# A change to a kernel

A Trainium2 kernel in raw Bass. Each change is traced through the code before it is run; then its result is given, and at the end why.

## The inputs

From the reference program:

~~~python
kernel_name = 'mk_vit_tower_postln_d1_tok_img768_r4_7d75a7'
~~~

The reference program's inputs, by name, type and shape:

~~~text
x: float32 [64, 3, 224, 224]
L0_tok_cls_token: float32 [1, 1, 192]
L0_tok_W: float32 [192, 6912]
L0_tok_b: float32 [192]
L0_attn_W_attn: float32 [192, 576]
L0_attn_b_attn: float32 [576]
L0_attn_W_proj: float32 [192, 192]
L0_attn_b_proj: float32 [192]
L0_ffn_ln1_g: float32 [192]
L0_ffn_ln1_b: float32 [192]
L0_ffn_qkv_w: float32 [576, 192]
L0_ffn_proj_w: float32 [192, 192]
L0_ffn_proj_b: float32 [192]
L0_ffn_ln2_g: float32 [192]
L0_ffn_ln2_b: float32 [192]
L0_ffn_gate_w: float32 [8, 192]
L0_ffn_gate_b: float32 [8]
L0_ffn_w1: float32 [8, 768, 192]
L0_ffn_b1: float32 [8, 768]
L0_ffn_w2: float32 [8, 192, 768]
L0_ffn_b2: float32 [8, 192]
~~~

## The kernel

This version passes the check below. Parts that the changes do not touch are left out, as marked.

~~~python
from contextlib import ExitStack
import numpy as np
import concourse.bass as bass
from concourse import mybir
F32 = mybir.dt.float32
I32 = mybir.dt.int32
ALU = mybir.AluOpType
ACT = mybir.ActivationFunctionType
AX_X = mybir.AxisListType.X
P = 128
BATCH, CHANNELS, SIDE = 64, 3, 224
IMGS = BATCH * CHANNELS
# ... lines 13 to 19 left out
DIM = 192
# ... lines 21 to 29 left out
KH = DIM // 2
# ... lines 31 to 38 left out
EXPERTS, HIDDEN, TOPK = 8, 768, 2
HT = HIDDEN // P
REST = DIM - P
W1_COLS = HIDDEN + HIDDEN // 2 + HT
TT = -(-TOKENS // P)
TPAD = TT * P
TC = 3 * P
NC = TT // 3
# ... lines 47 to 49 left out
def constants():
# ... lines 51 to 94 left out
    return {"dft": dft, "rank_row": np.ascontiguousarray(rank_row), "swaps": swaps, "rank": rank, "causal": causal, "spread": spread, "own_v": own_v, "identity": np.eye(P, dtype=np.float32),
# ... lines 96 to 99 left out
            "before": (n[:, None] < n[None, :]).astype(np.float32), "all_ones": np.ones((P, P), np.float32),
# ... lines 101 to 108 left out
def pipeline(eng, step, first, loops, end):
    for t in range(first):
        step(t, t)
    for start, stop, unroll in loops:
        with eng.Fori(start // unroll, stop // unroll) as body:
            for j in range(unroll):
                step(body * unroll + j, start + j)
        first = stop
    for t in range(first, end):
        step(t, t)
# ... lines 119 to 135 left out
def spectrum(nc, ctx, sem, xh, table, dft_in, power, w_tok, wt, wt_in, load_constants):
    sb = lambda name, shape, dt=F32: ctx.enter_context(nc.sbuf_tensor(name, shape, dt))
# ... lines 138 to 163 left out
    def program_sync(sp):
# ... lines 165 to 177 left out
        all_but_one, last_row = slice(0, FREQ - 1), slice(FREQ - 1, FREQ)
# ... lines 179 to 207 left out
    def program_pool(pool):
        def fold_group(g, j):
            pool.wait_ge(img_in[j % Y_RING], g // Y_RING * 16 + 16)
            at_least(pool, dft1_done, (g - FOLD_RING + 1) * UPG)
            pool.tensor_tensor(fold[:, j % FOLD_RING, 0], img[:, j % Y_RING, 0], img[:, j % Y_RING, 1], ALU.add
                               ).then_inc(fold_done, 1)
        def sum_group(g, j):
            pool.wait_ge(sq_done, UPG * (g + 1))
            at_least(pool, root_done, g - SS_RING + 1)
            for s in range(2):
                last = pool.tensor_tensor(ss[:, j % SS_RING, s], uv[:, j % UV_RING, s, :, 0:FREQ],
                                          uv[:, j % UV_RING, 1 - s, :, FREQ:PAIR], ALU.add)
            last.then_inc(ss_done, UPG)
        def step(t, j):
# ... lines 222 to 226 left out
        pipeline(pool, step, BODY_G, [(BODY_G, GROUPS, BODY_G)], GROUPS + SUM_LAG)
    def program_tensor(pe):
        pe.wait_ge(dft_in_s, 16)
        def first_dft(u, j):
# ... lines 231 to 234 left out
            for i in range(2):
                for chunk in range(2):
                    for part in range(2):
                        x0 = ((j % UPG) * 2 + i) * SIDE + chunk * HALF
                        col = chunk * PAIR + part * FREQ
                        last = pe.matmul(ps1[0:HALF, j % 2, i, col:col + FREQ],
                                         fold[:, j // UPG % FOLD_RING, part, x0:x0 + HALF],
                                         dft[:, part * FREQ:(part + 1) * FREQ], start=True, stop=True)
            last.then_inc(dft1_done, 1)
        def second_dft(u, j):
# ... lines 245 to 249 left out
            for part in range(2):
                last = pe.matmul(out[:, :, part * FREQ:(part + 1) * FREQ], dft[:, FREQ:PAIR],
                                 src[:, 1, :, (1 - part) * FREQ:(2 - part) * FREQ], start=True, stop=True)
            last.then_inc(dft2_done, 1)
        def step(t, j):
# ... lines 255 to 258 left out
        pipeline(pe, step, BODY_U, [(BODY_U, UNITS, BODY_U)], UNITS + S2_LAG)
    def program_scalar(act):
# ... lines 261 to 283 left out
        def step(t, j):
# ... lines 285 to 293 left out
        pipeline(act, step, BODY_U, [(BODY_U, UNITS, BODY_U)], UNITS + RT)
    def program_vector(dve):
        def fold_columns(u, j):
# ... lines 297 to 299 left out
            for part, op in ((0, ALU.add), (1, ALU.subtract)):
                last = dve.tensor_tensor(folded[:, j % A_RING, part], near, far[:, j % 2], op)
            last.then_inc(folded_done, 1)
        def fold_odd(g, j):
            dve.wait_ge(img_in[j % Y_RING], g // Y_RING * 16 + 16)
            at_least(dve, dft1_done, (g - FOLD_RING + 1) * UPG)
            dve.tensor_tensor(fold[:, j % FOLD_RING, 1], img[:, j % Y_RING, 0], img[:, j % Y_RING, 1], ALU.subtract
                              ).then_inc(odd_fold, 1)
        def combine(u, j):
# ... lines 309 to 313 left out
            for part, op in ((0, ALU.subtract), (1, ALU.add)):
                last = dve.tensor_tensor(uv[:, j // UPG % UV_RING, part, i0:i0 + 2, :], even, odd[:, j % 2], op)
            last.then_inc(uv_done, 1)
        ODD = S2_LAG
        def step(t, j):
# ... lines 319 to 325 left out
        pipeline(dve, step, BODY_U, [(BODY_U, UNITS - BODY_U, BODY_U)], UNITS + ODD)
    return program_sync, program_pool, program_tensor, program_scalar, program_vector, stored, root_done
def tokens_of_rings(nc, ctx, sem, rank_row, swaps, index_in, a, table, raw, wt, wt_in, x_all, spare, W, xT, spectrum_done):
    ps = W["psum"]
    sb = lambda name, shape, dt=F32: ctx.enter_context(nc.sbuf_tensor(name, shape, dt))
# ... lines 331 to 361 left out
    def by_pairs(eng, step):
        def pair(q, jq):
            for chunk in range(CHUNKS):
                step(q * CHUNKS + chunk, jq * CHUNKS + chunk, q)
        pipeline(eng, pair, 2, [(2, PAIRS, 2)], PAIRS)
    FINISH_AT, TURN_AT, COPY_AT, PROJECT_AT, K_AT, Q_AT, CLS_TURN_AT = 2, 3, 5, 6, 7, 8, 3
    def program_sync(sp):
        spectrum_done(sp)
        for dst, src in ((ring_pos[:, :, :], a["ring_pos"]), (b_tok[:, :], a["b_tok"].to_broadcast([P, DIM])),
                         (cls[:, :], a["cls"].to_broadcast([BATCH, DIM])),
                         (cls_pos[:, :], a["cls_pos"].to_broadcast([BATCH, DIM]))):
# ... lines 373 to 377 left out
        ones = a["all_ones"].rearrange("(h p) n -> h (p n)", h=2)[:, 0:xT.shape[2]]
# ... lines 379 to 386 left out
    def program_pool(pool):
# ... lines 388 to 396 left out
        def step(n, j):
# ... lines 398 to 409 left out
        for n in range(STEPS):
            step(n, n)
# ... lines 412 to 415 left out
    def program_tensor(pe):
# ... lines 417 to 440 left out
        def step(n, j, pair):
# ... lines 442 to 458 left out
        for n in range(STEPS):
            step(n, n, n // CHUNKS)
        turn(PAIRS, PAIRS)
        busy_work(pe, W, ps[:, 7, :], 1)
        project(PAIRS, PAIRS)
        busy_work(pe, W, ps[:, 7, :], 3)
    def program_scalar(act):
        def batch_copies(b, j):
# ... lines 467 to 472 left out
            part = ps[0:KH, 2, 0:2 * P].rearrange("p (h n) -> p h n", h=2)[:, :, 0:n]
            act.activation(lanes_at(first, count), part.rearrange("p h (s b) -> p h s b", b=BATCH), ACT.Copy)
            at_least(act, batch_mm, b)
            act.activation(batchT[0:KH, j % 2, :, 0:n], part, ACT.Copy).then_inc(batch_set, 1)
        def batch_q(b, j):
# ... lines 478 to 481 left out
            part = ps[0:KH, 3, 0:2 * P].rearrange("p (h n) -> p h n", h=2)[:, :, 0:n]
            act.activation(by_position(q_all, first, count), part.rearrange("p h (s b) -> p h s b", b=BATCH), ACT.Copy
# ... lines 484 to 491 left out
        def step(n, j, pair):
# ... lines 493 to 509 left out
        by_pairs(act, step)
        batch_copies(PAIRS, PAIRS)
        batch_q(PAIRS, PAIRS)
    def program_vector(dve):
# ... lines 514 to 517 left out
        dve.tensor_tensor(cls[:, :], cls[:, :], cls_pos[:, :], ALU.add).then_inc(cls_set, 1)
        dve.tensor_tensor(ring_pos[:, :, :], ring_pos[:, :, :], b_tok[:, None, :].to_broadcast([P, BINS // 2, DIM]),
                          ALU.add).then_inc(adds_set, 1)
        dve.wait_ge(adds_set, 1)
        def finish(q, j):
            dve.wait_ge(points_used, (q + 1) * CHUNKS)
            dve.tensor_tensor(tok[:, bass.ds(q, 1), :], ps[:, j % 2, None, 0:DIM], ring_pos[:, bass.ds(q, 1), :], ALU.add
                              ).then_inc(tok_out, 1)
        def batch_k(b, h):
# ... lines 527 to 530 left out
            part = ps[0:KH, 4, h * P:h * P + n].rearrange("p (s b) -> p s b", b=BATCH)
            dve.tensor_tensor(by_position(k_own[:, h], first, count),
                              part[:, None, :, :].to_broadcast([KH, HPH, count, BATCH]),
                              W["own"][:, :, None, None].to_broadcast([KH, HPH, count, BATCH]), ALU.mult).then_inc(k_out, 1)
        def join_ends(t):
            at_least(dve, patch_stored[t % 2], t // 2 * 16)
            for e in range(2):
                dve.wait_ge(ends_scaled_done, 2 * t + e + 1)
                dve.scalar_tensor_tensor(
# ... lines 540 to 543 left out
                    op0=ALU.mult, op1=ALU.add).then_inc(patch_done, 1)
        def step(n, j, pair):
            if isinstance(n, int) and j == PATCH_AT:
                for t in range(PATCHES):
                    join_ends(t)
            dve.wait_ge(scaled_done, n + 1)
            at_least(dve, points_used, n - SWAPPED + 1)
            for half in range(2):
                kept = rows[:, j % RING, half, :].rearrange("p (d b) -> p d b", b=BATCH)
                other = scaled[:, j % SCALED, half, :].rearrange("p (d b) -> p d b", b=BATCH)
                last = dve.scalar_tensor_tensor(out=points[:, j % SWAPPED].rearrange("p c s h b -> p (c s) h b")[:, :, half, :],
                                                in0=kept, scalar=swaps[:, 1, bass.ds(2 * n + half, 1)], in1=other,
                                                op0=ALU.mult, op1=ALU.add)
            last.then_inc(points_done, 1)
            q, chunk = j // CHUNKS, j % CHUNKS
            if q >= 1 and chunk == FINISH_AT:
                finish(pair - 1, q - 1)
            for h in range(2):
                if chunk == K_AT + h:
                    batch_k(pair, h)
        by_pairs(dve, step)
        finish(PAIRS - 1, PAIRS - 1)
        for h in range(2):
            batch_k(PAIRS, h)
    def done(eng):
        eng.wait_ge(cls_stored, 16)
# ... lines 570 to 575 stand in the diff
        pe.matmul(wide, W["identity"], W["all_ones"][:, None, :].to_broadcast([P, 4, P]), start=True, stop=True)
class Chain:
    def __init__(self, eng, sem, per):
        self.eng, self.sem, self.per = eng, sem, per
    def begin(self, item):
        self.base, self.n = item * self.per, 0
    def did(self, ins):
        self.n += 1
        return ins.then_inc(self.sem, 1)
    def wait(self):
        self.eng.wait_ge(self.sem, self.base + self.n)
    def end(self):
        assert self.n == self.per, self.n
def attention_buffers(sb, space):
    sizes = [AUNITS // 2 * UI * DIM, 2 * 2 * DIM, 4 * 2 * HEADS * SEQ, 2 * LANES * P, 2 * 2 * DIM]
    at = [sum(sizes[:n]) for n in range(6)]
    v_half = lambda buf: buf.rearrange("p (u r g e) -> p u r g e", u=AUNITS // 2, g=2, r=LANES)
    return {
        "v_own": [v_half(space[0:HS, at[0]:at[1]]), v_half(sb("v_own", [HS, sizes[0]])[:])],
        "v": space[:, at[1]:at[2]].rearrange("p (r n) -> p r n", r=2),
        "s": space[:, at[2]:at[3]].rearrange("p (r h t) -> p r h t", r=4, t=SEQ),
        "pT": space[0:HS, at[3]:at[4]].rearrange("p (r n) -> p r n", r=2),
        "o": space[:, at[4]:at[5]].rearrange("p (r h d) -> p r h d", r=2, d=HEAD),
# ... lines 599 to 605 left out
def inverse_root(pool, W, var, sem, done_before):
    pool.tensor_scalar(var, var, EPS, None, ALU.add).then_inc(sem, 1)
    pool.wait_ge(sem, done_before + 1)
    pool.tensor_tensor(var, var, W["minus_half"][:, :, None].to_broadcast([P, var.shape[1], 1]), ALU.pow
# ... lines 610 to 612 left out
        last = dve.bn_stats(st[:, t, :], x[:, t, :])
# ... lines 614 to 616 left out
        last = dve.bn_aggr(mv[:, t, :], st[:, t, :])
    last.then_inc(sem, 1)
def normalise(dve, c, x, mv, out, powed, sem):
    dve.wait_ge(powed, 2 * (c + 1))
    for t in range(c * 3, c * 3 + 3):
        last = dve.tensor_scalar(out[:, t, :], x[:, t, :], mv[:, t, 0:1], mv[:, t, 1:2], ALU.subtract, ALU.mult)
    last.then_inc(sem, 1)
def attention(sem, name, W, B, layer, raw, x_all, ready):
    S = lambda n: sem(f"{name}_{n}")
    psum = W["psum"]
# ... lines 627 to 632 left out
    SCORE_BANK, TURN_BANK, VALUE_BANK, V_BANK, BACK_BANK, OWN_BANK = 0, 1, 2, 3, 3, 4
    X_BANK, QK_BANK, OUT_BANK = 4, (6, 7, 1, 2), 4
    raw_in = [S(f"raw_in{c}") for c in range(NC)] if not L1 else None
    x_tr, xT_done, qk_mm, q_act, k_dve = [S(n) if L1 else None for n in ("x_tr", "xT", "qk_mm", "q_act", "k_dve")]
    v_mm, v_out, own_mm, v_done = S("v_mm"), S("v_out"), S("own_mm"), S("v_done")
    t_tr, tT_done, twice = [S(n) if L1 else None for n in ("t_tr", "tT", "twice")]
    stat0, pow0 = [S(n) if not L1 else None for n in ("stat0", "pow0")]
    xin_done = W["xin_done"]
    sc_mm, maxed, less, exped, summed = S("sc"), S("maxed"), S("less"), S("exp"), S("sum")
    p_tr, pT_done, av, o_done, o_tr, oT_done = S("p_tr"), S("pT"), S("av"), S("o"), S("o_tr"), S("oT")
    proj, z_done, stat1, pow1, normed = S("proj"), S("z"), S("stat1"), S("pow1"), S("normed")
    lanes = xT[0:KH].rearrange("p h (b s) -> p h b s", s=LANE)
    def images_of(c):
        first, last = [min(BATCH, n * TC // SEQ) for n in (c, c + 1)]
        return first, BATCH if c == NC - 1 else last
# ... lines 648 to 656 left out
    def qk_complete(eng):
        if L1:
            eng.wait_ge(q_act, NC * 2)
            eng.wait_ge(k_dve, NC * 2)
# ... lines 661 to 677 left out
    def program_sync(sp):
        if not L1:
            ready(sp)
            for c in range(NC):
# ... lines 682 to 684 left out
            sp.dma_start(x_all[0:TAIL, TT - 1, :], raw[SHARE_T * P:TOKENS, :]).then_inc(raw_in[NC - 1], 16)
# ... lines 686 to 689 left out
    def program_pool(pool):
        pool.wait_ge(W["in"], W["in_n"])
        pool.wait_ge(W["fills_set"], 2)
        for c in range(NC if L1 else NC + 1):
            if c < NC:
# ... lines 695 to 699 left out
            if L1:
                pool.wait_ge(z_done, 3 * (c + 1))
                part = slice(c * 3, c * 3 + 3)
                pool.tensor_tensor(x_all[:, part, :], z[:, part, :], x_all[:, part, :], ALU.add).then_inc(twice, 1)
    def program_tensor(pe):
# ... lines 705 to 725 left out
        def project_v(u):
            if L1:
                pe.wait_ge(xT_done, 2 * min(NC, -(-(u + 1) * UT // TC)))
# ... lines 729 to 737 left out
        def own_values(u):
            pe.wait_ge(v_out, u + 1)
            at_least(pe, v_done, u)
            for r in range(LANES):
                lane = slice(r * LANE, r * LANE + SEQ)
# ... lines 743 to 764 left out
        def values(u):
# ... lines 766 to 768 left out
            for g in range(2):
                for h in range(2):
                    for r in range(LANES):
                        at = (g * 2 + h) * P + r * LANE
                        last = pe.matmul(psum[r * LANE:(r + 1) * LANE, VALUE_BANK, (g * 2 + h) * KH:(g * 2 + h + 1) * KH],
# ... lines 774 to 779 left out
            at_least(pe, oT_done, u)
            for n in range(LANES):
                last = pe.transpose(psum[0:KH, BACK_BANK, n * P:(n + 1) * P],
                                    o[:, u % 2, n * HPH:(n + 1) * HPH, :].rearrange("p h d -> p (h d)"), W["identity"])
            last.then_inc(o_tr, 1)
        def out_projection(t):
            if t == 0:
                pe.wait_ge(W["pads_set"], 17)
                pe.wait_ge(v_done, G)
            pe.wait_ge(oT_done, output_units(t))
            at_least(pe, z_done, t - 3)
            for h in range(2):
                last = pe.matmul(psum[:, OUT_BANK + t % 4, 0:DIM], xT[0:KH + h, h, t * P:(t + 1) * P],
                                 W["wp"][0:KH + h, h, :], start=(h == 0), stop=(h == 1))
            last.then_inc(proj, 1)
        def t_transposes(c):
            pe.wait_ge(normed, c + 1)
            at_least(pe, tT_done, 2 * c)
            for h in range(2):
                for i in range(3):
                    last = pe.transpose(psum[0:KH, h, i * P:(i + 1) * P],
                                        W["normed"][:, c * 3 + i, h * KH:(h + 1) * KH], W["identity"])
            last.then_inc(t_tr, 1)
        def router_logits(c):
# ... lines 804 to 810 stand in the diff
            x_transposes(0)
            x_transposes(1)
            projections(0)
            x_transposes(2)
            projections(1)
            projections(2)
        else:
            pe.wait_ge(W["pads_set"], 17)
            qk_complete(pe)
        by_units([(1, scores), (0, project_v), (1, own_values), (2, p_transposes), (3, values), (4, o_transposes)],
                 out_projection)
        if L1:
            pe.wait_ge(less, G)
            pe.wait_ge(o_done, G)
# ... lines 825 to 830 stand in the diff
    def program_scalar(act):
        act.wait_ge(W["in"], W["in_n"])
        def copy_xT(c):
            for h in range(2):
                act.wait_ge(x_tr, 2 * c + h + 1)
                for at, img, count, pos, n in lane_parts(c):
                    last = act.activation(lanes[:, h, img:img + count, pos:pos + n],
                                          psum[0:KH, X_BANK + h, at:at + count * n].rearrange("p (b s) -> p b s", s=n),
                                          ACT.Identity, scale=W["g1"][:, h:h + 1], bias=W["b1"][:, h:h + 1])
                last.then_inc(xT_done, 1)
        def copy_q(c):
            first, last_img = images_of(c)
            for t in range(2):
                act.wait_ge(qk_mm, c * 4 + t + 1)
                act.activation(q[:, t, first * SEQ:last_img * SEQ], psum[0:KH, QK_BANK[t], 0:(last_img - first) * SEQ], ACT.Copy
                               ).then_inc(q_act, 1)
        def copy_v(u):
            act.wait_ge(v_mm, u + 1)
            at_least(act, own_mm, u - 1)
            act.activation(v[:, u % 2, :], psum[:, V_BANK, 0:2 * DIM], ACT.Copy).then_inc(v_out, 1)
        def exponent(u):
            act.wait_ge(less, u + 1)
            act.activation(s[:, u % 4], s[:, u % 4], ACT.Exp, scale=SCALE).then_inc(exped, 1)
# ... lines 854 to 873 left out
        if L1:
            for c in range(NC):
                act.wait_ge(t_tr, c + 1)
                for h in range(2):
                    act.activation(W["tT"][:, h, c * TC:(c + 1) * TC], psum[0:KH, h, 0:TC], ACT.Identity,
                                   scale=W["g2"][:, h:h + 1], bias=W["b2"][:, h:h + 1]).then_inc(tT_done, 1)
                store_rows(act, c)
    def store_rows(act, c):
        act.wait_ge(normed, c + 1)
        full = min((c + 1) * 3, SHARE_T)
        for to, cols in ((slice(0, DIM), slice(0, DIM)), (slice(DIM, 2 * P), slice(P, DIM))):
            act.dma_start(W["rows_n"][c * TC:full * P, to].rearrange("(t p) e -> p t e", p=P),
                          W["normed"][:, c * 3:full, cols]).then_inc(W["rows_stored"], 16)
            if c == NC - 1:
                act.dma_start(W["rows_n"][SHARE_T * P:TOKENS, to], W["normed"][0:TAIL, SHARE_T, cols]
                              ).then_inc(W["rows_stored"], 16)
    def program_vector(dve):
        dve.wait_ge(W["in"], W["in_n"])
        def place_k(c):
            first, last_img = images_of(c)
            n = (last_img - first) * SEQ
            for h in range(2):
                dve.wait_ge(qk_mm, c * 4 + 3 + h)
                dve.tensor_tensor(k_own[:, h, :, first * SEQ:last_img * SEQ],
                                  psum[0:KH, QK_BANK[2 + h], None, 0:n].to_broadcast([KH, HPH, n]),
                                  W["own"][:, :, None].to_broadcast([KH, HPH, n]), ALU.mult).then_inc(k_dve, 1)
        if L1:
            for c in range(NC):
                place_k(c)
        marks = 1 if L1 else 2
        def mask_and_max(u):
# ... lines 905 to 907 left out
            if not L1:
                dve.tensor_tensor(s[:, u % 4], scores, W["causal"][:, None, :].to_broadcast([P, 2 * HEADS, SEQ]), ALU.add
# ... lines 910 to 914 left out
            dve.tensor_tensor(s[:, u % 4], scores, mx[:, u, :, None].to_broadcast([P, 2 * HEADS, SEQ]), ALU.subtract
                              ).then_inc(less, 1)
        def sums(u):
            dve.wait_ge(exped, u + 1)
            dve.tensor_reduce(rs[:, u, :], s[:, u % 4], AX_X, ALU.add).then_inc(summed, 1)
            dve.wait_ge(summed, 2 * u + 1)
            dve.reciprocal(rs[:, u, :], rs[:, u, :]).then_inc(summed, 1)
        def share_out(u):
            dve.wait_ge(av, u + 1)
            dve.wait_ge(summed, 2 * (u + 1))
            at_least(dve, o_tr, u - 1)
            dve.tensor_tensor(o[:, u % 2], psum[:, VALUE_BANK, 0:2 * DIM].rearrange("p (h d) -> p h d", d=HEAD),
                              rs[:, u, :, None].to_broadcast([P, 2 * HEADS, HEAD]), ALU.mult).then_inc(o_done, 1)
        def place_v(u):
            dve.wait_ge(own_mm, u + 1)
            for r in range(0, LANES, 2):
                last = dve.tensor_tensor(v_own[u // (G // 2)][:, u % (G // 2), r:r + 2],
                                         psum[0:HS, OWN_BANK + r:OWN_BANK + r + 2, 0:2 * DIM].rearrange(
                                             "p r (g e) -> p r g e", g=2),
                                         W["own_v"][:, None, None, :].to_broadcast([HS, 2, 2, DIM]), ALU.mult)
            last.then_inc(v_done, 1)
        by_units([(1, mask_and_max), (2, sums), (1, place_v), (3, share_out)])
        for c in range(NC + 1 if L1 else NC + 2):
            if c < NC:
                if not L1:
                    dve.wait_ge(raw_in[c], 32 if c == NC - 1 else 16)
                for t in range(c * 3, c * 3 + 3):
                    dve.wait_ge(proj, t + 1)
                    dve.tensor_tensor(z[:, t, :], psum[:, OUT_BANK + t % 4, 0:DIM], x_all[:, t, :], ALU.add
# ... lines 944 to 946 left out
            if 1 <= c <= NC:
# ... lines 948 to 953 left out
        dve.wait_ge(normed, NC)
    def done(eng):
        eng.wait_ge(normed, NC)
        if L1:
            eng.wait_ge(tT_done, 2 * NC)
            eng.wait_ge(twice, NC)
    return program_sync, program_pool, program_tensor, program_scalar, program_vector, done
def experts(nc, ctx, sem, W, x_all, rows_n, acc, out, attention_done):
    sb = lambda n, shape, dt=F32: ctx.enter_context(nc.sbuf_tensor(f"moe_{n}", shape, dt))
    S = lambda n: sem(f"moe_{n}")
    w1, normed = W["w1_buf"], W["normed"]
    w2 = W["w2_buf"]
    rowin = sb("rowin", [P, 4, 2 * P])
    rowT = sb("rowT", [P, 2, 2, P])
    w1_now = sb("w1_now", [P, 2, W1_COLS])
    hT = W["z"].rearrange("p t e -> p (t e)")[:, 0:2 * HIDDEN].rearrange("p (r n) -> p r n", r=2)
    y = sb("y", [P, 4, DIM])
    logits = sb("logits", [P, TT, EXPERTS])
    top = sb("top", [P, TT, 8])
    topi = sb("topi", [P, TT, 8], mybir.dt.uint32)
    topf = sb("topf", [P, TT, TOPK])
    e21 = sb("e21", [P, TT])
    den = sb("den", [P, TT])
    share = sb("share", [P, TT, TOPK])
    pick = sb("pick", [P, TOPK, TT, EXPERTS])
# ... lines 979 to 984 stand in the diff
    upto = sb("upto", [P, EXPERTS, EXPERTS])
    end = sb("end", [P, EXPERTS])
    start = sb("start", [P, EXPERTS])
    place = sb("place", [P, TT, EXPERTS])
    picked = sb("picked", [P, TOPK, TT, EXPERTS])
    shared = sb("shared", [P, TOPK, TT, EXPERTS])
    slot_f = sb("slot_f", [P, TOPK, TT])
    slot = sb("slot", [P, TOPK, TT], I32)
    at_i = sb("at_i", [P, 2, TOPK * TT], I32)
    at_f = sb("at_f", [P, 2, TOPK * TT])
    at_lane = W["tT_all"].rearrange("p a n -> p (a n)").rearrange("p (n m) -> p n m", m=P)
    at_tile = sb("at_tile", [P, TOPK * TT, MT])
    sent = sb("sent", [P, TOPK * TT, 2, MT])
    unused = sb("unused", [P, MT])
    source = sb("source", [P, MT], I32)
    target = sb("target", [P, MT], I32)
    slot_share = sb("slot_share", [P, MT])
    past = sb("past", [1, MT, EXPERTS])
    tile_f = sb("tile_f", [1, MT])
    tile_expert = sb("tile_expert", [1, MT], I32)
    st = sb("st", [P, TT, 6])
    mv = sb("mv", [P, TT, 2])
    psum = W["psum"]
    w2_in, route_mm, route, e_done, counted, slot_done = (
        S("w2_in"), S("route_mm"), S("route"), S("e_done"), S("counted"), S("slot"))
    row_in, x_tr, rowT_done, w1_set, h_mm, g_done, y_mm, y_done = (
        [S(f"row_in{i}") for i in range(4)], S("x_tr"), S("rowT"), S("w1_set"), S("h_mm"), S("g_done"),
        S("y_mm"), S("y"))
    marked, found, rows_known, base_stored, added = S("marked"), S("found"), S("rows_known"), S("base_stored"), S("added")
    back_in = [S(f"back_in{c}") for c in range(NC)]
    cw_set, cw_tr, cwT_done, b2_mm, biased = S("cw_set"), S("cw_tr"), S("cwT"), S("b2_mm"), S("biased")
    stat, powed, final, out_done = S("stat"), S("pow"), S("final"), S("out")
    STORED = 16 * (2 * NC + 2)
# ... lines 1018 to 1024 stand in the diff
            for lag, f in parts:
                if not isinstance(n, int) or lag <= n < MT + lag:
                    f(n - lag, (j - lag) % U)
        first = 2 * U
        pipeline(eng, step, first, [(first, MT, U)], MT + lags)
    def expert_of(i, engine):
        return nc.values_load(tile_expert[0:1, bass.ds(i, 1)], engines=[engine], min_val=0, max_val=EXPERTS - 1,
                              skip_runtime_bounds_check_because="the table is clamped to the last expert")
    def program_sync(sp):
        attention_done(sp)
        for e in range(0, EXPERTS, 2):
            sp.dma_start(w2[:, e:e + 2], W["w2"][e * HT:(e + 2) * HT].rearrange("(e m) p n -> p e m n", m=HT)
                         ).then_inc(w2_in, 16)
        def by_chunks(c):
            full = min((c + 1) * 3, SHARE_T)
            return slice(c * TC, full * P), slice(c * 3, full)
        sp.wait_ge(W["fills_set"], 1)
        sp.dma_start(acc[TOKENS:TOKENS + P, :], W["zeros"]).then_inc(base_stored, 16)
        for c in range(NC):
            sp.wait_ge(biased, 3 * (c + 1))
            rows, tiles_of = by_chunks(c)
            sp.dma_start(acc[rows, :].rearrange("(t p) e -> p t e", p=P), x_all[:, tiles_of, :]).then_inc(base_stored, 16)
        sp.dma_start(acc[SHARE_T * P:TOKENS, :], x_all[0:TAIL, SHARE_T, :]).then_inc(base_stored, 16)
        sp.wait_ge(added, 16 * MT)
        for c in range(NC):
            rows, tiles_of = by_chunks(c)
            sp.dma_start(x_all[:, tiles_of, :], acc[rows, :].rearrange("(t p) e -> p t e", p=P)).then_inc(back_in[c], 16)
        sp.dma_start(x_all[0:TAIL, SHARE_T, :], acc[SHARE_T * P:TOKENS, :]).then_inc(back_in[NC - 1], 16)
        flat = out.rearrange("b s e -> (b s) e")
        for c in range(NC):
# ... lines 1055 to 1059 left out
        sp.wait_ge(out_done, 16 * (NC + 1))
    def program_pool(pool):
        pool.wait_ge(W["rows_stored"], STORED)
        pool.wait_ge(rows_known, 1)
        def fetch(i):
            at_least(pool, x_tr, i - 3)
            pool.indirect_dma_start(out=rowin[:, i % 4, :], out_offset=None, in_=rows_n,
                                    in_offset=bass.IndirectOffsetOnAxis(ap=source[:, i, None], axis=0)
                                    ).then_inc(row_in[i % 4], 16)
        def add(i):
            pool.wait_ge(y_done, i + 1)
            if i == 0:
                pool.wait_ge(rows_known, 2)
                pool.wait_ge(base_stored, 16 * (NC + 2))
            else:
                pool.wait_ge(added, 16 * i)
            pool.indirect_dma_start(out=acc, out_offset=bass.IndirectOffsetOnAxis(ap=target[:, i, None], axis=0),
                                    in_=y[:, i % 4, :], in_offset=None, compute_op=ALU.add).then_inc(added, 16)
        for i in range(MT + AHEAD):
            if i < MT:
                fetch(i)
            if i >= AHEAD:
                add(i - AHEAD)
        for c in range(NC):
            pool.wait_ge(stat, 2 * (c + 1))
            inverse_root(pool, W, mv[:, c * 3:c * 3 + 3, 1:2], powed, 2 * c)
# ... lines 1086 to 1099 stand in the diff
            last = pe.transpose(psum[0:EXPERTS, 3 + t // 4, t % 4 * P:(t % 4 + 1) * P], cw[:, t, :], W["identity"])
        last.then_inc(cw_tr, 1)
        pe.wait_ge(cwT_done, 3)
        for t in range(TT):
            pe.matmul(psum[:, BIAS_BANK[t // 2], t % 2 * DIM:(t % 2 + 1) * DIM], cwT[:, t * P:(t + 1) * P], W["b2"],
                      start=True, stop=True).then_inc(b2_mm, 1)
        pe.wait_ge(marked, 3)
        for n in range(TOPK * TT):
# ... lines 1108 to 1113 stand in the diff
        def row_transposes(i, j):
            pe.wait_ge(row_in[j], i // 4 * 16 + 16)
            at_least(pe, rowT_done, 2 * i)
            pe.transpose(psum[:, 0, 0:P], rowin[:, j, 0:P], W["identity"])
            last = pe.transpose(psum[:, 0, P:2 * P], rowin[:, j, P:2 * P], W["identity"])
            last.then_inc(x_tr, 1)
        def hidden(i, j):
            pe.wait_ge(rowT_done, 2 * (i + 1))
            pe.wait_ge(w1_set, i + 1)
            at_least(pe, g_done, 2 * (i - 1))
            def block_of(m):
                return psum[:, 1 + j % 2 * 2 + m % 2, m // 2 * P:(m // 2 + 1) * P]
            for m in range(HT):
                pe.matmul(block_of(m), w1_now[:, j % 2, m * P:(m + 1) * P], rowT[:, j % 2, 0, :], start=(m < 2), stop=False)
            for m in range(HT):
                part = slice(m % 2 * REST, (m % 2 + 1) * REST)
                last = pe.matmul(block_of(m), w1_now[part, j % 2, HIDDEN + m // 2 * P:HIDDEN + (m // 2 + 1) * P],
                                 rowT[part, j % 2, 1, :], start=False, stop=(m >= HT - 2))
                if m >= HT - 2:
                    last.then_inc(h_mm, 1)
        def results(i, j):
            e = expert_of(i, mybir.EngineType.PE)
            pe.wait_ge(g_done, 2 * (i + 1))
            at_least(pe, y_done, i - 1)
            for m in range(HT):
                last = pe.matmul(psum[:, 6 + j % 2, 0:DIM], hT[:, j % 2, m * P:(m + 1) * P],
                                 w2[:, bass.ds(e, 1), m, :].rearrange("p a n -> p (a n)"),
                                 start=(m == 0), stop=(m == HT - 1))
# ... lines 1142 to 1148 stand in the diff
            n = min(4, TT - 4 * b) * P
            act.activation(cwT[:, b * 4 * P:b * 4 * P + n], psum[0:EXPERTS, 3 + b, 0:n], ACT.Copy).then_inc(cwT_done, 1)
        act.activation(e21[:, 0:1], e21[:, 0:1], ACT.Gelu)
        def copy_rowT(i, j):
            act.wait_ge(x_tr, i + 1)
            at_least(act, h_mm, 2 * (i - 1))
            for k in range(2):
                act.activation(rowT[:, j % 2, k, :], psum[:, 0, k * P:(k + 1) * P], ACT.Identity,
                               scale=W["g2_rows"][:, k:k + 1], bias=W["be2_rows"][:, k:k + 1]).then_inc(rowT_done, 1)
        def gelu(i, j):
            at_least(act, y_mm, i - 1)
            act.wait_ge(h_mm, 2 * (i + 1))
            for m in range(HT):
                last = act.activation(hT[:, j % 2, m * P:(m + 1) * P],
                                      psum[:, 1 + j % 2 * 2 + m % 2, m // 2 * P:(m // 2 + 1) * P], ACT.Gelu,
                                      bias=w1_now[:, j % 2, W1_COLS - HT + m, None])
                if m % 3 == 2:
                    last.then_inc(g_done, 1)
        by_tiles(act, [(0, copy_rowT), (1, gelu)])
# ... lines 1168 to 1188 stand in the diff
            last = dve.tensor_tensor(pick[:, k], W["iota"][:, None, 0:EXPERTS].to_broadcast([P, TT, EXPERTS]),
                                     topf[:, :, k, None].to_broadcast([P, TT, EXPERTS]), ALU.is_equal)
        c.did(last)
        c.wait()
        c.did(dve.tensor_tensor(both[:, 0:TT, :], pick[:, 0], pick[:, 1], ALU.add))
# ... lines 1194 to 1199 stand in the diff
        c.did(dve.reciprocal(share[:, :, 0], den[:, :]))
        c.wait()
        c.did(dve.tensor_tensor(share[:, :, 1], e21[:, :], share[:, :, 0], ALU.mult))
        c.wait()
        dve.memset(share[TAIL:P, SHARE_T, :], 0.0).then_inc(share_set, 1)
        dve.wait_ge(share_set, 1)
        for k in range(TOPK):
            dve.tensor_tensor(shared[:, k], pick[:, k], share[:, :, k, None].to_broadcast([P, TT, EXPERTS]),
                              ALU.mult).then_inc(share_set, 1)
        dve.wait_ge(share_set, 1 + TOPK)
        dve.tensor_tensor(cw[:, :, :], shared[:, 0], shared[:, 1], ALU.add).then_inc(cw_set, 1)
        dve.wait_ge(route_mm, 1)
        c.did(dve.tensor_copy(count[:, :], psum[:, 1, TT * EXPERTS:(TT + 1) * EXPERTS]))
        c.wait()
        c.did(dve.tensor_tensor(over[:, :, :], count[:, :, None].to_broadcast([P, EXPERTS, TT]),
                                W["multiples"][:, None, :].to_broadcast([P, EXPERTS, TT]), ALU.is_gt))
        c.wait()
        c.did(dve.tensor_reduce(tiles[:, :], over[:, :, :], AX_X, ALU.add))
        c.wait()
        c.did(dve.tensor_tensor(upto[:, :, :], tiles[:, None, :].to_broadcast([P, EXPERTS, EXPERTS]), W["not_past"],
                                ALU.mult))
        c.wait()
        c.did(dve.tensor_reduce(end[:, :], upto[:, :, :], AX_X, ALU.add))
        c.wait()
        dve.tensor_tensor(start[:, :], end[:, :], tiles[:, :], ALU.subtract).then_inc(sh, 1)
        dve.tensor_tensor(past[:, :, :], end[0:1, None, :].to_broadcast([1, MT, EXPERTS]),
                          W["iota"][0:1, 0:MT, None].to_broadcast([1, MT, EXPERTS]), ALU.is_le).then_inc(sh, 1)
        dve.wait_ge(sh, 2)
        dve.tensor_reduce(tile_f[:, :], past[:, :, :], AX_X, ALU.add).then_inc(sh, 1)
        dve.scalar_tensor_tensor(out=place[:, :, :], in0=start[:, None, :].to_broadcast([P, TT, EXPERTS]),
                                 scalar=float(P), in1=psum[:, 1, 0:TT * EXPERTS].rearrange("p (t e) -> p t e", t=TT),
                                 op0=ALU.mult, op1=ALU.add).then_inc(sh, 1)
        dve.wait_ge(sh, 4)
        dve.tensor_scalar(tile_f[:, :], tile_f[:, :], float(EXPERTS - 1), None, ALU.min).then_inc(sh, 1)
        for k in range(TOPK):
            dve.tensor_tensor(picked[:, k], pick[:, k], place[:, :, :], ALU.mult).then_inc(sh, 1)
        dve.wait_ge(sh, 5 + TOPK)
        dve.tensor_reduce(slot_f[:, :, :], picked[:, :, :, :], AX_X, ALU.add).then_inc(sh, 1)
        dve.wait_ge(sh, 6 + TOPK)
        c.did(dve.tensor_copy(slot[:, :, :], slot_f[:, :, :]))
        c.wait()
        dve.sem_inc(slot_done, 1)
        slots = slot.rearrange("p k t -> p (k t)")
        dve.tensor_scalar(at_i[:, 0, :], slots, P - 1, None, ALU.bitwise_and).then_inc(ah, 1)
        dve.tensor_scalar(at_i[:, 1, :], slots, 7, None, ALU.logical_shift_right).then_inc(ah, 1)
        dve.wait_ge(ah, 2)
        dve.tensor_copy(at_f[:, :, :], at_i[:, :, :]).then_inc(ah, 1)
        dve.wait_ge(ah, 3)
        N = TOPK * TT
        dve.tensor_tensor(at_tile[:, :, :], W["iota"][:, None, 0:MT].to_broadcast([P, N, MT]),
                          at_f[:, 1, :, None].to_broadcast([P, N, MT]), ALU.is_equal).then_inc(ah, 1)
        dve.tensor_tensor(at_lane[:, :, :], W["lanes"][:, None, :].to_broadcast([P, N, P]),
                          at_f[:, 0, :, None].to_broadcast([P, N, P]), ALU.is_equal).then_inc(marked, 1)
        dve.wait_ge(ah, 4)
        dve.wait_ge(share_set, 1)
        tiles_at = at_tile.rearrange("p (k t) m -> p k t m", k=TOPK)
        sent_of = sent.rearrange("p (k t) a m -> p k t a m", k=TOPK)
        for k in range(TOPK):
            last = dve.tensor_tensor(sent_of[:, k, :, 0, :], tiles_at[:, k],
                                     W["token_no"][:, :, None].to_broadcast([P, TT, MT]), ALU.mult)
        last.then_inc(marked, 1)
        for k in range(TOPK):
            last = dve.tensor_tensor(sent_of[:, k, :, 1, :], tiles_at[:, k],
                                     share[:, :, k, None].to_broadcast([P, TT, MT]), ALU.mult)
# ... lines 1264 to 1266 left out
        for t in range(TT):
            dve.wait_ge(b2_mm, min(TT, t // 2 * 2 + 2))
            dve.tensor_tensor(x_all[:, t, :], psum[:, BIAS_BANK[t // 2], t % 2 * DIM:(t % 2 + 1) * DIM], x_all[:, t, :],
                              ALU.add).then_inc(biased, 1)
        dve.wait_ge(found, 1)
        dve.tensor_scalar(source[:, :], psum[:, 2, 0:MT], -1.0, 0.0, ALU.add, ALU.max).then_inc(rows_known, 1)
        dve.tensor_scalar(unused[:, :], psum[:, 2, 0:MT], 0.0, W["spare_row"], ALU.is_equal, ALU.mult).then_inc(ah, 1)
        dve.tensor_copy(slot_share[:, :], psum[:, 2, MT:2 * MT]).then_inc(ah, 1)
        dve.wait_ge(ah, 6)
        dve.scalar_tensor_tensor(out=target[:, :], in0=psum[:, 2, 0:MT], scalar=-1.0, in1=unused[:, :],
                                 op0=ALU.add, op1=ALU.add).then_inc(rows_known, 1)
        dve.wait_ge(slot_done, 2)
        dve.wait_ge(W["w1_in"], 16 * EXPERTS)
        def place_w1(i, j):
            e = expert_of(i, mybir.EngineType.DVE)
            at_least(dve, g_done, 2 * (i - 1))
            dve.tensor_copy(w1_now[:, j % 2, None, :], w1[:, bass.ds(e, 1), :]).then_inc(w1_set, 1)
        def copy_y(i, j):
            dve.wait_ge(y_mm, i + 1)
            at_least(dve, added, 16 * (i - 3))
            dve.tensor_scalar(y[:, j, :], psum[:, 6 + j % 2, 0:DIM], slot_share[:, bass.ds(i, 1)], None, ALU.mult
                              ).then_inc(y_done, 1)
        by_tiles(dve, [(0, place_w1), (2, copy_y)])
        for c in range(NC + 1):
            if c < NC:
                dve.wait_ge(back_in[c], 32 if c == NC - 1 else 16)
# ... lines 1293 to 1299 stand in the diff
          "wqk0", "wv0", "bqk0", "bv0", "wp0", "bp0", "wqk1", "wv1", "wp1", "bp1",
          "g1", "be1", "g2", "be2", "gate", "gate_b", "w1", "w2", "b2", "g2_rows", "be2_rows"]
def build(nc, a, out):
    dram = lambda name, rows, cols: nc.dram_tensor(name, (rows, cols), F32, kind="Internal").ap()
    table = dram("power_table", ROWS, RECORD)
    raw = dram("ring_tokens", TOKENS, DIM)
    rows_n = dram("normed_rows", TOKENS, 2 * P)
    acc = dram("result_rows", TOKENS + P, DIM)
    with ExitStack() as ctx:
        sem = lambda name: ctx.enter_context(nc.semaphore(name))
        rank_row = ctx.enter_context(nc.sbuf_tensor("rank_row", list(a["rank_row"].shape), I32))
        swaps = ctx.enter_context(nc.sbuf_tensor("swaps", list(a["swaps"].shape), F32))
        index_in, wt_in = sem("index_in"), sem("wt_in")
        power = ctx.enter_context(nc.sbuf_tensor("power", [P, R_BUFS, FREQ * 2 * BATCH], F32))
        again = power[:].rearrange("p u n -> p (u n)")
        K_SIZE = HEADS * TOKENS
        W1_SIZE, W2_SIZE = EXPERTS * W1_COLS, EXPERTS * HT * DIM
        WT_SIZE = CHANNELS * 2 * CHUNKS * DIM
        WT_AT = R_BUFS * FREQ * 2 * BATCH - WT_SIZE
        k_own = again[0:KH, 0:K_SIZE].rearrange("p (a h t) -> p a h t", a=2, t=TOKENS)
        wt = again[:, WT_AT:].rearrange("p (c s k e) -> p c s k e", c=CHANNELS, s=2, e=DIM)
        w1_buf = again[:, 0:W1_SIZE].rearrange("p (e n) -> p e n", e=EXPERTS)
        w2_buf = again[:, K_SIZE:K_SIZE + W2_SIZE].rearrange("p (e m n) -> p e m n", e=EXPERTS, m=HT)
        sb = lambda n, shape, dt=F32: ctx.enter_context(nc.sbuf_tensor(n, shape, dt))
        fills_set, pads_set, loaded, w1_in = sem("fills_set"), sem("pads_set"), sem("loaded"), sem("w1_in")
        loads = []
        def constant(name, shape, *, source=None, broadcast=False):
            buf = sb(f"c_{name}", shape)
            src = a[source or name]
            loads.append((buf[:], src.to_broadcast(shape) if broadcast else src))
            return buf[:]
        shared = {}
        for name, shape in (("identity", [P, P]), ("own", [KH, HPH]), ("before", [P, P]), ("all_ones", [P, P]),
# ... lines 1333 to 1349 left out
        moe = dict(gate_b=constant("gate_b", [P, EXPERTS], broadcast=True), b2=constant("b2", [EXPERTS, DIM]),
# ... lines 1351 to 1362 left out
        psum = ctx.enter_context(nc.psum_tensor("psum", [P, 8, 512], F32))
# ... lines 1364 to 1366 left out
        tT_all = sb("tT", [P, 2, TPAD])
        xT, q = sb("xT", [KH + 1, 2, BATCH * LANE]), sb("q", [KH, 2, TPAD])
        shared.update(psum=psum, minus_half=minus_half[:, :], fills_set=fills_set, pads_set=pads_set,
                      tT=tT_all[0:KH], tT_all=tT_all[:], normed=sb("normed", [P, TT, DIM]),
                      z=sb("z", [P, TT, DIM]), xT=xT, q=q, k_own=k_own, q_out=sem("q_out"), k_out=sem("k_out"), logits_mm=sem("logits_mm"),
# ... lines 1372 to 1375 left out
        moe.update(w2=a["w2"], w2_buf=w2_buf, zeros=zeros[:, :])
# ... lines 1377 to 1437 left out
def kernel(**inputs):
# ... lines 1439 to 1449 left out
    arrays = dict(
# ... lines 1451 to 1458 left out
        gate=i["L0_ffn_gate_w"].T, gate_b=i["L0_ffn_gate_b"][None],
# ... lines 1460 to 1472 left out
~~~

## The check

Each version is built for the chip and then run in the instruction-level simulator with its race detector on. The run must end, and the outputs must be finite and agree with the reference within bounds. A version can fail by a data race, a semaphore race, a deadlock, NaN or inf, wrong values, a read of memory that it has not written, or a refusal by the build. The simulator fills memory that was never written with NaN and refuses most reads of bytes that still belong to an earlier tile.

## Change 1, to the kernel above

~~~diff
--- before.py
+++ after.py
@@ -570,6 +570,7 @@
         eng.wait_ge(tok_stored, 32)
         eng.wait_ge(turned, PAIRS + 1)
     return program_sync, program_pool, program_tensor, program_scalar, program_vector, done, store_tokens
+LOGIT_BANK = (2, 5, 6)
 def busy_work(pe, W, bank, count):
     wide = bank.rearrange("p (r n) -> p r n", n=P)
     for _ in range(count):
@@ -804,7 +805,7 @@
             pe.wait_ge(tT_done, 2 * (c + 1))
             for t in range(c * 3, c * 3 + 3):
                 for h in range(2):
-                    last = pe.matmul(psum[:, 2, t * EXPERTS:(t + 1) * EXPERTS], W["tT"][:, h, t * P:(t + 1) * P],
+                    last = pe.matmul(psum[:, LOGIT_BANK[c], t * EXPERTS:(t + 1) * EXPERTS], W["tT"][:, h, t * P:(t + 1) * P],
                                      W["gate"][:, h, :], start=(h == 0), stop=(h == 1))
             last.then_inc(W["logits_mm"], 1)
         if L1:
@@ -825,6 +826,7 @@
             pe.wait_ge(pT_done, G)
             for c in range(NC + 1):
                 if c < NC:
+                    busy_work(pe, W, psum[:, VALUE_BANK + 1, :], (1, 2, 0)[c])
                     t_transposes(c)
                 if c >= 1:
                     router_logits(c - 1)
@@ -979,6 +981,7 @@
     cw = sb("cw", [P, TT, EXPERTS])
     cwT = sb("cwT", [EXPERTS, TPAD])
     both = sb("both", [P, TT + 1, EXPERTS])
+    earlier = sb("earlier", [P, 2, TT + 1, EXPERTS])
     count = sb("count", [P, EXPERTS])
     over = sb("over", [P, EXPERTS, TT])
     tiles = sb("tiles", [P, EXPERTS])
@@ -1018,7 +1021,8 @@
     AHEAD = 5
     BIAS_BANK = (6, 7, 0, 5, 4)
     U = 4
-    ROUTE_MARKS = 16
+    ROUTE_MARKS = 12
+    LEVELS = 4
     def by_tiles(eng, parts):
         lags = max(lag for lag, _ in parts)
         def step(n, j):
@@ -1086,14 +1090,13 @@
     def program_tensor(pe):
         attention_done(pe)
         pe.wait_ge(W["in"], W["in_n"])
+        busy_work(pe, W, psum[:, 3, :], 2)
         pe.wait_ge(counted, 1)
-        pe.matmul(psum[:, 1, 0:(TT + 1) * EXPERTS], W["before"], both[:, :, :].rearrange("p t e -> p (t e)"),
-                  start=True, stop=False)
-        for ahead in range(TT):
-            later = TT - ahead
-            last = pe.matmul(psum[:, 1, (ahead + 1) * EXPERTS:(TT + 1) * EXPERTS].rearrange("p (t e) -> p t e", t=later),
-                             W["all_ones"], both[:, ahead, None, :].to_broadcast([P, later, EXPERTS]),
-                             start=False, stop=(ahead == TT - 1))
+        counts = psum[:, 1, 0:(TT + 1) * EXPERTS]
+        pe.matmul(counts, W["before"], both[:, :, :].rearrange("p t e -> p (t e)"), start=True, stop=False)
+        pe.wait_ge(summed, LEVELS + 1)
+        last = pe.matmul(counts, W["all_ones"], earlier[:, (LEVELS - 1) % 2].rearrange("p t e -> p (t e)"),
+                         start=False, stop=True)
         last.then_inc(route_mm, 1)
         pe.wait_ge(cw_set, 1)
         for t in range(TT):
@@ -1108,6 +1111,7 @@
             last = pe.matmul(psum[:, 2, 0:2 * MT], at_lane[:, n, :], sent[:, n].rearrange("p a m -> p (a m)"),
                              start=(n == 0), stop=(n == TOPK * TT - 1))
         last.then_inc(found, 1)
+        busy_work(pe, W, psum[:, 3, :], 2)
         pe.wait_ge(biased, TT)
         pe.wait_ge(w2_in, 16 * EXPERTS // 2)
         pe.wait_ge(slot_done, 2)
@@ -1142,7 +1146,7 @@
             last.then_inc(y_mm, 1)
         by_tiles(pe, [(0, row_transposes), (1, hidden), (2, results)])
     def program_scalar(act):
-        act.wait_ge(route, 3)
+        act.wait_ge(apart, 1)
         act.activation(e21[:, :], e21[:, :], ACT.Exp).then_inc(e_done, 1)
         act.wait_ge(cw_tr, 1)
         for b in range(3):
@@ -1168,21 +1172,26 @@
     def program_vector(dve):
         attention_done(dve)
         dve.wait_ge(W["in"], W["in_n"])
+        def top_two(n):
+            part = slice(n * 3, n * 3 + 3)
+            dve.wait_ge(W["logits_mm"], n + 1)
+            dve.tensor_tensor(logits[:, part, :], psum[:, LOGIT_BANK[n], n * 3 * EXPERTS:(n + 1) * 3 * EXPERTS].rearrange(
+                "p (t e) -> p t e", t=3), W["gate_b"][:, None, :].to_broadcast([P, 3, EXPERTS]), ALU.add).then_inc(ranked, 1)
+            dve.wait_ge(ranked, 3 * n + 1)
+            for t in range(n * 3, n * 3 + 3):
+                last = dve.max(top[:, t, :], logits[:, t, :])
+            last.then_inc(ranked, 1)
+            dve.wait_ge(ranked, 3 * n + 2)
+            if n == NC - 1:
+                dve.tensor_tensor(e21[:, :], top[:, :, 1], top[:, :, 0], ALU.subtract).then_inc(apart, 1)
+            for t in range(n * 3, n * 3 + 3):
+                last = dve.max_index(topi[:, t, :], top[:, t, :], logits[:, t, :])
+            last.then_inc(ranked, 1)
+        for n in range(NC):
+            top_two(n)
         c = Chain(dve, route, ROUTE_MARKS)
         c.begin(0)
-        dve.wait_ge(W["logits_mm"], NC)
-        c.did(dve.tensor_tensor(logits[:, :, :], psum[:, 2, 0:TT * EXPERTS].rearrange("p (t e) -> p t e", t=TT),
-                                W["gate_b"][:, None, :].to_broadcast([P, TT, EXPERTS]), ALU.add))
-        c.wait()
-        for t in range(TT):
-            last = dve.max(top[:, t, :], logits[:, t, :])
-        c.did(last)
-        c.wait()
-        c.did(dve.tensor_tensor(e21[:, :], top[:, :, 1], top[:, :, 0], ALU.subtract))
-        for t in range(TT):
-            last = dve.max_index(topi[:, t, :], top[:, t, :], logits[:, t, :])
-        c.did(last)
-        c.wait()
+        dve.wait_ge(ranked, 3 * NC)
         c.did(dve.tensor_copy(topf[:, :, :], topi[:, :, 0:TOPK]))
         c.wait()
         for k in range(TOPK):
@@ -1194,6 +1203,15 @@
         c.wait()
         dve.memset(both[:, TT, :], 0.0)
         dve.memset(both[TAIL:P, SHARE_T, :], 0.0).then_inc(counted, 1)
+        dve.memset(earlier[:, :, 0, :], 0.0)
+        dve.wait_ge(counted, 1)
+        dve.tensor_copy(earlier[:, 1, 1:TT + 1, :], both[:, 0:TT, :]).then_inc(summed, 1)
+        for level in range(LEVELS):
+            step, old, new = 1 << level, earlier[:, (level + 1) % 2], earlier[:, level % 2]
+            dve.wait_ge(summed, level + 1)
+            dve.tensor_copy(new[:, 1:step + 1, :], old[:, 1:step + 1, :])
+            dve.tensor_tensor(new[:, step + 1:, :], old[:, step + 1:, :], old[:, 1:TT + 1 - step, :], ALU.add
+                              ).then_inc(summed, 1)
         dve.wait_ge(e_done, 1)
         c.did(dve.tensor_scalar(den[:, :], e21[:, :], 1.0, None, ALU.add))
         c.wait()
@@ -1293,7 +1311,7 @@
                 statistics(dve, c, x_all, st, mv, stat)
             if c >= 1:
                 normalise(dve, c - 1, x_all, mv, normed, powed, final)
-    sh, ah, share_set = S("sh"), S("ah"), S("share_set")
+    sh, ah, share_set, summed, ranked, apart = S("sh"), S("ah"), S("share_set"), S("summed"), S("ranked"), S("apart")
     return program_sync, program_pool, program_tensor, program_scalar, program_vector
 INPUTS = ["dft", "rank_row", "swaps", "ring_pos", "cls_pos", "causal", "spread", "own_v", "identity", "own", "before", "all_ones", "iota",
           "lanes", "spare_row", "token_no", "multiples", "not_past", "x", "cls", "w_tok", "b_tok",
~~~

### Trace

1. The diff, hunk by hunk.
- Module level: `LOGIT_BANK = (2, 5, 6)`.
- `router_logits(c)`: output moves from bank 2 to `LOGIT_BANK[c]`, columns unchanged.
- L1 tail of attention: `busy_work` on bank `VALUE_BANK + 1` = 3, counts (1, 2, 0).
- `experts`: new SBUF buffer `earlier` [P, 2, TT+1, 8].
- `ROUTE_MARKS` 16 to 12; `LEVELS = 4`.
- PE: `busy_work` on bank 3 twice; the counts group in bank 1 becomes two matmuls, the second after `summed` 5.
- ACT: `route` 3 becomes `apart` 1.
- DVE: `top_two(n)` on `ranked` and `apart` replaces the head of the chain.
- DVE: a scan over `earlier` with `summed`.
- Three new semaphores.

2. Sizes. `LOGIT_BANK` has three entries and NC = TT // 3. `BIAS_BANK[t // 2]` has five entries and `cwT_done` reaches 3, so TT = 9 and NC = 3. `(1, 2, 0)[c]` is indexed only under `if c < NC`, so c is 0, 1, 2. The index is in range.

3. Can logits in banks 5 and 6 meet the out-projection readers? `out_projection(t)` writes bank `4 + t % 4`: t=1 and t=5 use bank 5, t=2 and t=6 use bank 6. DVE reads them in the z adds. `router_logits(1)` waits `tT_done >= 4`, which needs ACT's copies after `t_tr` 2, which needs `normed >= 2`. Chunk 1's normalisation follows the adds of t=3..5 on DVE, whose queue is strict FIFO in the Trainium skill's TensorE page. So the t=1 and t=5 reads are over. At most, the adds still possible then are t=6, 7, 8 in banks 6, 7, 4, not 5. `router_logits(2)` needs `normed` 3, after t=8, so bank 6 is quiet too. All PE projections precede these matmuls in PE program order. `OWN_BANK` reads (bank 4 upward) ended by `pe.wait_ge(v_done, G)` at t=0. No overlap remains.

4. Are the logit groups right? Each t has start on h=0 and stop on h=1 before the next t, so the `first_mm` clear that the Trainium skill's PSUM page describes hits no open group. Chunk 1 writes columns 24..47 of bank 5; chunk 2 writes 48..71 of bank 6. `top_two(1)` reads bank 5, columns 24:48, as [P,3,8]; `top_two(2)` reads 48:72 of bank 6. They match.

5. Attention's `busy_work` in bank 3: who may still be reading? Users are `copy_v` (V_BANK 3) and the copies out of BACK_BANK 3. `own_values` waits `v_out` for each unit, so the last V copy is complete. `out_projection` waits `oT_done, output_units(t)`; the body of `output_units` is left out, but tile 8 holds the last tokens and consumes the last unit's oT, the last of ACT's copies out of BACK_BANK. Nothing later reads bank 3 in this layer: `t_transposes` uses banks 0 and 1, and logits use 2, 5, 6. The operand [P,4,128] is 512 fp32, one bank.

6. Experts' `busy_work`, first call: it follows `attention_done(pe)`; DVE is then reading 2, 5, 6 and bank 3 has no reader. Second call after `found`: ACT's cwT copy of bank 3 was covered by `pe.wait_ge(cwT_done, 3)`. DVE then reads bias banks 6, 7, 0, 5, 4 and bank 2. Bank 3 is free, and `hidden`, which writes it next, is on PE.

7. `ranked` by hand. n=0: add gives 1, last max gives 2, last max_index gives 3; waits are 1 and 2. n=1: 4, 5, 6 with waits 4 and 5. n=2: 7, 8, 9 with waits 7 and 8. The e21 subtraction sits after wait 8, and all nine `top` rows are written by then. `dve.wait_ge(ranked, 9)` precedes the `topf` copy. The removed `logits_mm` wait is replaced by n+1 each, ending at 3. Only DVE increments `ranked`.

8. ACT on `apart`: its one increment rides the e21 subtraction. Exp overwrites e21; later DVE readers (`den`, `share`) follow `dve.wait_ge(e_done, 1)`. `max_index` does not touch e21. ACT's dummy Gelu on e21 comes after `cw_tr`, hence after `cw_set` and those reads.

9. Chain count. Remaining `did` calls: topf, pick, both, den, reciprocal, share 1, count, over, tiles, upto, end, slot: 12. The removed ones are logits, max, e21, max_index: 4. 16 - 4 = 12 agrees with `ROUTE_MARKS`.

10. Scan values. Slot k of half 1 starts as both[k-1], k = 1..9.
- Level 0, step 1: old half 1, new half 0; slot 1 copied, slots 2..9 = old[2:10] + old[1:9], 8 each.
- Level 1, step 2: old 0, new 1; slots 1..2 copied, 3..9 add old[1:8], 7 each.
- Level 2, step 4: old 1, new 0; 1..4 copied, 5..9 add old[1:6], 5 each.
- Level 3, step 8: old 0, new 1; 1..8 copied, slot 9 adds old[1:2].
Half 1 then holds in slot k the sum of both[0..k-1]. PE reads `(LEVELS - 1) % 2` = 1. The old loop added all_ones times both[ahead] to columns ahead+1..9: the same sums, and slot 9 is the total for `count`. The values are small integers, exact in fp32.

11. Scan ordering. Is half 1 overwritten at level 1 while level 0 reads it? Level 1 waits `summed >= 2`, raised by level 0's add, the last reader. The unmarked copy is ahead of the marked add on FIFO DVE. The DRAIN warning in the Trainium skill's VectorE page concerns reads with no semaphore between; each level has one. The initial copy of `both` waits `counted` 1, after both memsets. Slot 0 of each half is zeroed ahead of the copy and never rewritten, so PE reads written bytes there. Total increments are 1 + 4 = 5 and PE waits for 5.

12. Counts group: start on the first matmul, none on the second, and no other bank 1 write between. The earlier ACT readers of bank 1 finished with `tT_done` 6. Deadlock? DVE finishes the scan before waiting `e_done`; `e_done` needs only `apart`, issued earlier; `route_mm` is waited after `cw_set`. No cycle.

13. Reuse of banks 2, 5, 6: cw transposes touch 3, 4, 5 after `cw_set`, bias banks follow, and bank 2's `found` group follows `marked`; all come after DVE's logit reads. `at_lane` overlays tT, and DVE writes it after `route_mm`, so PE's logits reads are over.

14. Build side: `earlier` adds 640 B per partition; the total cannot be formed from the printed lines. Three semaphores with distinct names are added. DVE inputs in the scan all start at partition 0. `summed` inside `experts` is its own closure variable, assigned before the programs are returned.

15. Weighing: no fault was found. The riskiest new access is the logits of chunk 1 in bank 5 beside DVE's z reads; `pe.wait_ge(tT_done, 2 * (c + 1))` closes it through `normed`. The forecast is a pass, with small remaining doubt over the unseen space total.

Verdict before the run: it passes the check (chance of passing: 90 in 100).

### Result

The version passed the check. It also gave the right result on a Trainium2 chip.

## Why change 1 passed

A near version failed with a data race:

~~~text
PsumBankConflict: PSUM bank conflict (core 0): DVE READ(psum) and the earlier PE WRITE(psum) both use PSUM bank 2, partitions 0-31, and nothing orders them: the earlier instruction is PE instruction #2467 and engine DVE is only synchronized with PE instructions through #2455.
Prior Instruction I-3536 :  PE Matmult out=[dt.float32@psum_set+1088:[[4096, 128], [1, 8]]] in=[dt.float32@c_gate_set+8:[[16, 96], [1, 8]], dt.float32@tT_set+2176:[[2304, 96], [1, 128]]] start_tensor_calc=False stop_tensor_calc=True tile_size=(128, 128) tile_position=(0, 0)  update:S[logits_mm]++1
[cut]
~~~

From that version to this one:

~~~diff
--- before.py
+++ after.py
@@ -571,4 +571,5 @@
         eng.wait_ge(turned, PAIRS + 1)
     return program_sync, program_pool, program_tensor, program_scalar, program_vector, done, store_tokens
+LOGIT_BANK = (2, 5, 6)
 def busy_work(pe, W, bank, count):
     wide = bank.rearrange("p (r n) -> p r n", n=P)
@@ -805,5 +806,5 @@
             for t in range(c * 3, c * 3 + 3):
                 for h in range(2):
-                    last = pe.matmul(psum[:, 2, t * EXPERTS:(t + 1) * EXPERTS], W["tT"][:, h, t * P:(t + 1) * P],
+                    last = pe.matmul(psum[:, LOGIT_BANK[c], t * EXPERTS:(t + 1) * EXPERTS], W["tT"][:, h, t * P:(t + 1) * P],
                                      W["gate"][:, h, :], start=(h == 0), stop=(h == 1))
             last.then_inc(W["logits_mm"], 1)
@@ -1175,5 +1176,5 @@
             part = slice(n * 3, n * 3 + 3)
             dve.wait_ge(W["logits_mm"], n + 1)
-            dve.tensor_tensor(logits[:, part, :], psum[:, 2, n * 3 * EXPERTS:(n + 1) * 3 * EXPERTS].rearrange(
+            dve.tensor_tensor(logits[:, part, :], psum[:, LOGIT_BANK[n], n * 3 * EXPERTS:(n + 1) * 3 * EXPERTS].rearrange(
                 "p (t e) -> p t e", t=3), W["gate_b"][:, None, :].to_broadcast([P, 3, EXPERTS]), ALU.add).then_inc(ranked, 1)
             dve.wait_ge(ranked, 3 * n + 1)
~~~

`top_two(n)` reads chunk n's logits after only `dve.wait_ge(W["logits_mm"], n + 1)`. PE may then still be writing later chunks in `router_logits`. The old code waited for `NC`, so nothing was being written when DVE read.

What keeps the early reads safe is `LOGIT_BANK = (2, 5, 6)`, used by both writer and reader. `top_two(0)` reads bank 2 while PE can write banks 5 and 6; `top_two(1)` reads bank 5 while PE can write bank 6; `top_two(2)` waits for all three increments.

The near version kept every chunk in bank 2. Its message names PE's write at `psum_set+1088`, which is 2 × 512 + 64: bank 2, t = 8, chunk 2's last matmul. The ordering reached only #2455. That is twelve before #2467, and chunks 1 and 2 are six matmuls each, so the unordered DVE read is likely `top_two(0)`'s. Its columns are 0 to 23, against columns 64 to 71 written.

Disjoint columns do not help. The deciding rule is in the message and in the Trainium skill's PSUM page: two engines on one bank and quadrant must be ordered, whatever the address.

Reuse of banks 5 and 6 after the z adds is closed by `pe.wait_ge(tT_done, 2 * (c + 1))`, through `normed`.

The trace in hindsight. The outcome was reached with the main risk only partly closed. Step 4 matched banks and columns and step 7 replayed `ranked`, but no step asked whether DVE's read of chunk n overlaps PE's write of a later chunk, which is what the near version broke. Step 15 called the z reads in bank 5 the riskiest access instead.

Recounts hold: 12 chain marks, 5 `summed` increments, 9 `ranked`, 640 B. Step 3's "adds still possible" for t=6..8 rests on the left-out lines of the normalising loop, and step 5 partly on the unseen `output_units` body. The pass settles the space doubt of step 14.

To carry over. When a reader's wait on a PSUM producer is loosened from all chunks to one, check which bank the producer may still be writing for later chunks. Separate columns of one bank and quadrant do not make the two engines' accesses safe.
